# A change to a kernel

A Trainium2 kernel in raw Bass. Each change is traced through the code before it is run; then its result is given, and at the end why.

## The inputs

From the reference program:

~~~python
kernel_name = 'mk_gnn_ffn_d1_gnn_r8_9b7e7c'
~~~

The reference program's inputs, by name, type and shape:

~~~text
x: float32 [1250, 768]
src: int32 [21250]
dst: int32 [21250]
L0_gnn_W1: float32 [1024, 768]
L0_gnn_att_src1: float32 [8, 128]
L0_gnn_att_dst1: float32 [8, 128]
L0_gnn_b1: float32 [1024]
L0_gnn_W2: float32 [768, 1024]
L0_gnn_att_src2: float32 [1, 768]
L0_gnn_att_dst2: float32 [1, 768]
L0_gnn_b2: float32 [768]
L0_ffn_fc1_w: float32 [384, 768]
L0_ffn_fc1_b: float32 [384]
L0_ffn_fc2_w: float32 [768, 384]
L0_ffn_fc2_b: float32 [768]
L0_ffn_gate_pair: float32 [6, 2, 768]
L0_ffn_atom_in_w: float32 [5, 384, 768]
L0_ffn_atom_in_b: float32 [5, 384]
L0_ffn_atom_out_w: float32 [5, 768, 384]
L0_ffn_atom_out_b: float32 [5, 768]
L0_ffn_balance_bias: float32 [6, 2]
~~~

## The kernel

This version passes the check below. Parts that the changes do not touch are left out, as marked.

~~~python
from contextlib import ExitStack
import concourse.bass as bass
from concourse import mybir
F32 = mybir.dt.float32
F32R = mybir.dt.float32r
F16 = mybir.dt.float16
I32 = mybir.dt.int32
ACT = mybir.ActivationFunctionType
ALU = mybir.AluOpType
RMAX = bass.bass_isa.ReduceOp.max
N, D = 1250, 768
H, C = 8, 128
# ... lines 13 to 15 left out
NP = 125
NT = N // NP
NG = NT // 2
# ... lines 19 to 23 left out
NW = NT * SUB
# ... lines 25 to 61 left out
def ds(start, size):
    return bass.ds(start, size)
# ... lines 64 to 68 left out
def at(hh, k, lag):
    kk = k - lag
    return (kk // NG) % 2, kk % NG, 2 * NG * hh + kk, 2 * hh + kk // NG
# ... lines 72 to 75 left out
def gnn_ffn_kernel(nc, x, src_cols, dst_cols, dst_rows, W1, W1T, as1T, ad1T, b1c, W2, W2T, as2T, ad2T,
# ... lines 77 to 81 left out
    rden_d = nc.dram_tensor("reciprocal_scratch", (H, N), F32).ap()
    ctx = ExitStack()
    with ctx:
        def sb(name, shape, dt=F32, where=ctx):
            return where.enter_context(nc.sbuf_tensor(name, shape, dt))
        def sem(name):
            return ctx.enter_context(nc.semaphore(name))
        ident = sb("ident", [128, 128])
# ... lines 90 to 168 left out
        LC = sb("LC", [NP, NT, N])
        p1 = ExitStack()
        iota2 = sb("iota2", [CE, SUB * NP, 2], F16, p1)
        gcol = sb("gcol", [CE, COLS], F32, p1)
        r16 = sb("r16", [CE, COLS], F16, p1)
        g16 = [sb(f"g16_{p}", [CE, COLS], F16, p1) for p in range(2)]
        hotk = [sb(f"hotk{w}", [CE, TRIP, NP, 2], F16, p1) for w in range(SUB)]
        hotr = [sb(f"hotr{w}", [CE, TRIP, GW, 2], F16, p1) for w in range(SUB)]
        LCw = [sb(f"LCw{p}", [NP, SUB * GW], F32, p1) for p in range(2)]
        stats = [sb(f"stats{p}", [NP, 2, 6], F32, p1) for p in range(2)]
        mv = [sb(f"mv{p}", [NP, 2], F32, p1) for p in range(2)]
        var = [sb(f"var{p}", [NP, 1], F32, p1) for p in range(2)]
        rstd = sb("rstd", [NP, NT], F32, p1)
        nmr = [sb(f"nmr{p}", [NP, 1], F32, p1) for p in range(2)]
        xin = [sb(f"xin{p}", [NP, D], F32, p1) for p in range(2)]
        xn = [sb("xn0", [NP, D], F32, p1), None]
        w1_hi = sb("w1_hi", [128, KD, WH], F32R, p1)
        whole = ExitStack()
        w1_sb = sb("w1_sb", [128, KD, WH], F32, whole)
        whole.close()
        w1_lo = sb("w1_lo", [128, KD, WH], F32R, p1)
        xn[1] = sb("xn1", [NP, D], F32, p1)
        xT_hi = [sb(f"xT_hi{p}", [128, KD, NP], F32R, p1) for p in range(2)]
        whole = ExitStack()
        xT = [sb(f"xT{p}", [128, KD, NP], F32, whole) for p in range(2)]
        whole.close()
        xT_lo = [sb(f"xT_lo{p}", [128, KD, NP], F32R, p1) for p in range(2)]
        xT_first = sb("xT_first", [128, KD, NP], F32, p1)
        h1st = [sb(f"h1st{p}", [NP, HC], F32, p1) for p in range(2)]
        rows1 = sb("rows1", [H, 2, N], F32, p1)
        tile_rows = [sb(f"tile_rows{p}", [2 * H, NP], F32, p1) for p in range(2)]
        cols = [sb(f"cols{p}", [NP, 2 * H], F32, p1) for p in range(2)]
        p1.close()
        p3 = ExitStack()
        asb = [sb("asb0", [128, 2, N], F32, p3), None]
        L = [sb(f"L{r}", [NP, N], F32, p3) for r in range(4)]
        asb[1] = sb("asb1", [128, 2, N], F32, p3)
        nadh = [sb(f"nadh{q}", [NP, NT], F32, p3) for q in range(2)]
        mx = [sb(f"mx{q}", [NP, NT], F32, p3) for q in range(2)]
        nm = [sb(f"nm{q}", [NP, NT], F32, p3) for q in range(2)]
        den = [sb(f"den{q}", [NP, NT], F32, p3) for q in range(2)]
# ... lines 210 to 216 stand in the diff
        hT = sb("hT", [C, H, N], F32, p3)
        p3.close()
        p4 = ExitStack()
        w2_ctx = ExitStack()
        w2_hi = sb("w2_hi", [128, KC, D + 2], F32R, w2_ctx)
        w2_ctx.close()
        x2 = [sb(f"x2_{j}", [NP, D], F32, p4) for j in range(2)]
        fc1_sb = sb("fc1_sb", [128, KD, FH], F32, p4)
        fc2_sb = sb("fc2_sb", [128, KF, D], F32, p4)
        pad5 = sb("pad5", [128, 16], F32, p4)
        hi_ctx = ExitStack()
        h1Tt_hi = [sb(f"h1Tt_hi{p}", [C, H, NP], F32R, hi_ctx) for p in range(2)]
        hi_ctx.close()
        b2_sb = sb("b2_sb", [128, D], F32, p4)
        fc2b_sb = sb("fc2b_sb", [128, D], F32, p4)
        pad6 = sb("pad6", [128, 464], F32, p4)
        L5 = [sb(f"L5_{j}", [NP, N], F32, p4) for j in range(2)]
        LCt = sb("LCt", [NP, N], F32, p4)
        asb2 = sb("asb2", [NP, 2, N], F32, p4)
        h2_lo = sb("h2_lo", [NP, NT, D], F32R, p4)
        scr = sb("scr", [NCLS, D], F32, p4)
        as2c = [sb(f"as2c{p}", [NP, 1], F32, p4) for p in range(2)]
        mx5 = sb("mx5", [NP, 2], F32, p4)
        nm5 = sb("nm5", [NP, 2], F32, p4)
        den5 = sb("den5", [NP, 2], F32, p4)
        dn5 = sb("dn5", [NP, 2], F32, p4)
        rden5 = sb("rden5", [NP, 2], F32, p4)
        stats5 = [sb(f"stats5_{j}", [NP, 2, 6], F32, p4) for j in range(2)]
        mv5 = [sb(f"mv5_{j}", [NP, 2], F32, p4) for j in range(2)]
        var5 = [sb(f"var5_{j}", [NP, 1], F32, p4) for j in range(2)]
        rstd5 = [sb(f"rstd5_{j}", [NP, 1], F32, p4) for j in range(2)]
        atom_b = sb("atom_b", [128, NATOM * KF], F32, p4)
        tokT = sb("tokT", [128, KD, TOK], F32, p4)
        hid = sb("hid", [128, NATOM * KF, NCLS], F32, p4)
        pick = sb("pick", [128, NATOM, KF, NCLS], F32, p4)
        bal = sb("bal", [NCLS, 2], F32, p4)
        sq = sb("sq", [NCLS, 3], F32, p4)
        nr = sb("nr", [NCLS, 3], F32, p4)
        sr = sb("sr", [NCLS, 3], F32, p4)
        dots = sb("dots", [NCLS, 2], F32, p4)
        lg = [sb(f"lg{i}", [NCLS, 2], F32, p4) for i in range(4)]
        g1 = [sb(f"g1_{i}", [NCLS, 1], F32, p4) for i in range(6)]
        pad4 = sb("pad4", [128, 368], F32, p4)
        PT5_hi = sb("PT5_hi", [NP, NT, GW], F32R, p4)
        PT5_lo = sb("PT5_lo", [NP, NT, GW], F32R, p4)
        x2f = [sb(f"x2f{j}", [NP, D], F32, p4) for j in range(2)]
        y5 = [sb(f"y5_{j}", [NP, D], F32, p4) for j in range(2)]
        yT = sb("yT", [128, KD, 2, NP], F32, p4)
        pre = sb("pre", [128, 2 * PIECE], F32, p4)
        p4.close()
        bank = [ctx.enter_context(nc.psum_tensor(f"bank{b}", [128, 512], F32)) for b in range(8)]
        consts_made = sem("consts_made")
        att1_in, att_in, w1n_in, w2n_in, w2_in = (sem(n) for n in ("att1_in", "att_in", "w1n_in", "w2n_in", "w2_in"))
        w1_in = [sem(f"w1_in{i}") for i in range(KD // 2)]
        ffn_in, bias_in, edges_in = sem("ffn_in"), sem("bias_in"), sem("edges_in")
        attz_set = sem("attz_set")
        wattp, watt_done = sem("wattp"), sem("watt_done")
        w1_used, first_logits = sem("w1_used"), sem("first_logits")
        mean_step, sq_ready, h1_piece = (sem(n) for n in ("mean_step", "sq_ready", "h1_piece"))
        x_in = [sem(f"x_in{p}") for p in range(2)]
        stat_step, rstd_ready, xn_ready, xt_full, xT_ready = (
            sem(n) for n in ("stat_step", "rstd_ready", "xn_ready", "xt_full", "xT_ready"))
        logit_full, logit_rows, column_full, logit_done, h1_full, h1_out = (
            sem(n) for n in ("logit_full", "logit_rows", "column_full", "logit_done", "h1_full", "h1_out"))
        h1_stored = [sem(f"h1_stored{p}") for p in range(2)]
        rows_stored = sem("rows_stored")
        col_done, rows_full, rows_out = sem("col_done"), sem("rows_full"), sem("rows_out")
        span_step, span_turned, edge_step, plan_ready = (
            sem(n) for n in ("span_step", "span_turned", "edge_step", "plan_ready"))
        plan_step, g16_set = sem("plan_step"), sem("g16_set")
        hot_ready = [sem(f"hot_ready{w}") for w in range(SUB)]
        hot_used = [sem(f"hot_used{w}") for w in range(SUB)]
        cnt_full, ln_done, lc_done = (sem(n) for n in ("cnt_full", "ln_done", "lc_done"))
        lc_in = [sem(f"lc_in{g}") for g in range(NG)]
        lc_stored = [sem(f"lc_stored{p}") for p in range(2)]
        nmr_ready, asb_first = sem("nmr_ready"), sem("asb_first")
        as1c_out, row1_full, row1_out = sem("as1c_out"), sem("row1_full"), sem("row1_out")
        head_first = sem("head_first")
        head_in = [sem(f"head_in{q}") for q in range(2)]
# ... lines 296 to 304 stand in the diff
        lct_in, bo_in, t5_high = sem("lct_in"), sem("bo_in"), sem("t5_high")
        stt5, max5, nm5_ready, exp5 = sem("stt5"), sem("max5"), sem("nm5_ready"), sem("exp5")
        t5_full, t5_evac, y_full, y_evac = sem("t5_full"), sem("t5_evac"), sem("y_full"), sem("y_evac")
        dn5_done, rden5_done, agg5 = sem("dn5_done"), sem("rden5_done"), sem("agg5")
        x5_in, xb_done = sem("x5_in"), sem("xb_done")
        x2_done = [sem(f"x2_done{j}") for j in range(2)]
        ln_step, y_ready = sem("ln_step"), sem("y_ready")
        x2f_done = [sem(f"x2f_done{j}") for j in range(2)]
        hid_full, gelu_done, ffn_full = sem("hid_full"), sem("gelu_done"), sem("ffn_full")
        out_done = [sem(f"out_done{j}") for j in range(2)]
        out_stored = [sem(f"out_stored{j}") for j in range(2)]
        atom_in_sem = [sem(f"atom_in_sem{i}") for i in range(3)]
        atom_used, cls_in, hid_done = sem("atom_used"), sem("cls_in"), sem("hid_done")
        tokT_done, tok_saved, cand_read = sem("tokT_done"), sem("tok_saved"), sem("cand_read")
        pre_done, units_turned = sem("pre_done"), sem("units_turned")
        pick_zero, pick_done, gate_step, cls_done, cls_stored = (
            sem(n) for n in ("pick_zero", "pick_done", "gate_step", "cls_done", "cls_stored"))
        gate_exp, gate_root = sem("gate_exp"), sem("gate_root")
        w2_hi_done, w2_lo_done, tile_lo_done = sem("w2_hi_done"), sem("w2_lo_done"), sem("tile_lo_done")
        w1_hi_done, w1_lo_done, xT_lo_done = sem("w1_hi_done"), sem("w1_lo_done"), sem("xT_lo_done")
        powers_set, rstd5_ready = sem("powers_set"), sem("rstd5_ready")
        block = ctx.enter_context(nc.Block())
        @block.sync
        def _(sp):
            def load_x(t):
                for a, b in ROWS:
                    sp.dma_start(xin[t % 2][a:b, :], x[t * NP + a:t * NP + b, :]).then_inc(x_in[t % 2], 16)
            def store_lc(t):
                sp.wait_ge(lc_done, t + 1)
                flat = lc_d.rearrange("n m -> (n m)")[t * NP * N:(t + 1) * NP * N]
                for a, b in ROWS:
                    sp.dma_start(flat.rearrange("(w p r) -> p w r", w=SUB, p=NP)[a:b, :, :],
                                 LCw[t % 2][a:b, :].rearrange("p (w r) -> p w r", w=SUB)).then_inc(lc_stored[t % 2], 16)
            def load_lc(t):
                sp.wait_ge(lc_stored[t % 2], TWO * (t // 2 + 1))
                for a, b in ROWS:
                    sp.dma_start(LC[a:b, t, :], lc_d[t * NP + a:t * NP + b, :]).then_inc(lc_in[t // 2], 16)
            def load_w2n(k):
                sp.dma_start(w2n_sb[:, k, :], W2[k * 128:(k + 1) * 128, :]).then_inc(w2n_in, 16)
            for a, b in ((0, 80), (80, NS)):
# ... lines 345 to 357 left out
            sp.dma_start(b1_sb[:, :], b1c).then_inc(bias_in, 16)
            sp.dma_start(fc1b_sb[:, :], fc1b).then_inc(bias_in, 16)
            sp.wait_ge(sq_ready, 1)
            load_x(3)
            store_lc(0)
            for i in range(1, 8):
                store_lc(i)
                load_lc(i - 1)
            def load_features(q, h):
                for a, b in ROWS:
                    sp.dma_start(h1s[q][a:b, :, :], h1_d[:, ds(h * C, C)].rearrange("(s p) c -> p s c", p=NP)[a:b, :, :]
                                 ).then_inc(head_in[q], 16)
            def load_logits(q, h):
                row = row_d[ds(h, 1), :, :].rearrange("a b n -> a (b n)")
                sp.dma_start(asb[q][:, :, :].rearrange("p b n -> p (b n)"), row.to_broadcast([128, 2 * N])
                             ).then_inc(asb_in[q], 16)
            sp.wait_ge(rows_stored, 16)
            sp.wait_ge(cnt_full, NT)
            sp.dma_start(asb[0][:, :, 0:ROWN], row_d[0:1, :, 0:ROWN].to_broadcast([128, 2, ROWN])
                         ).then_inc(asb_first, 16)
            store_lc(8)
            load_lc(7)
            for p in range(2):
                sp.wait_ge(h1_stored[p], TWO * (NG - 1))
            sp.wait_ge(xn_ready, NT)
            for a, b in ROWS:
                sp.dma_start(h1s[0][a:b, 0:8, :], h1_d[0:FIRST, 0:C].rearrange("(s p) c -> p s c", p=NP)[a:b, :, :]
                             ).then_inc(head_first, 16)
            sp.wait_ge(h1_stored[0], TWO * NG)
            for a, b in ROWS:
                sp.dma_start(h1s[0][a:b, 8, :], h1_d[FIRST:FIRST + NP, 0:C][a:b, :]).then_inc(head_first, 16)
            store_lc(9)
            load_lc(8)
            for p in range(2):
                sp.wait_ge(h1_stored[p], TWO * NG)
            load_lc(9)
            sp.wait_ge(rows_stored, 32)
            sp.wait_ge(xt_full, NT)
            load_logits(1, 1)
            load_features(1, 1)
# ... lines 398 to 412 stand in the diff
            sp.dma_start(w2_sb[:, :, 0:D], W2T.rearrange("(k p) n -> p k n", p=128)).then_inc(w2_in, 16)
            def load_reciprocals(t):
                if t >= 2:
                    sp.wait_ge(scaled, t - 1)
# ... lines 417 to 425 stand in the diff
            sp.wait_ge(agg_out, NG * H)
            for p in range(2):
                sp.wait_ge(lc_stored[p], TWO * NG)
            def lc_load(n):
                if n > 0:
                    sp.wait_ge(max5, n)
                for a, b in ROWS:
                    sp.dma_start(LCt[a:b, :], lc_d[n * NP + a:n * NP + b, :]).then_inc(lct_in, 16)
            def out_store(i, j):
                first = NCLS if i == j == 0 else 0
                t = 2 * i + j
                sp.wait_ge(out_done[j], i + 1)
                for a, b in ((first, first + CUT), (first + CUT, NP)):
                    sp.dma_start(out[t * NP + a:t * NP + b, :], x2f[j][a:b, :]).then_inc(out_stored[j], 16)
            atoms = [(atom_inT, a) for a in range(NATOM)] + [(atom_outT, a) for a in range(NATOM)]
            def load_atom(s):
                which, a = atoms[s]
                if s >= 3:
                    sp.wait_ge(atom_used, s - 2)
                sp.dma_start(atom_w[s % 3][:, :].rearrange("p (k n) -> p k n", k=KD if s < NATOM else KF),
                             which[a].rearrange("(k p) n -> p k n", p=128)).then_inc(atom_in_sem[s % 3], 16)
            lc_load(0)
            sp.dma_start(atom_b[:, :], atom_inb).then_inc(cls_in, 16)
            for t in range(2, NT):
                load_reciprocals(t)
            lc_load(1)
            sp.wait_ge(h2_full, NT)
            lc_load(2)
            sp.dma_start(b2_sb[:, :], b2.to_broadcast([128, D])).then_inc(bias_in, 16)
            sp.dma_start(fc2b_sb[:, :], fc2b.to_broadcast([128, D])).then_inc(bias_in, 16)
            sp.dma_start(gp[:, :, :], gate_pair).then_inc(cls_in, 16)
            sp.dma_start(bal[:, :], balance).then_inc(cls_in, 16)
            sp.dma_start(fc1_sb[:, :, :], fc1T.rearrange("(k p) n -> p k n", p=128)).then_inc(ffn_in, 16)
            lc_load(3)
            for s in range(3):
                load_atom(s)
            sp.dma_start(fc2_sb[:, :, :], fc2T.rearrange("(k p) n -> p k n", p=128)).then_inc(ffn_in, 16)
            lc_load(4)
            sp.wait_ge(gate_step, 5)
            for r, rows in enumerate(([r for _, r in ATOM_SRC], [l for l, _ in ATOM_SRC])):
# ... lines 466 to 500 left out
        def _(pool):
            pool.memset(ident[:, :], 0.0).then_inc(consts_made, 1)
            pool.wait_ge(consts_made, 1)
            pool.affine_select(out=ident[:, :], in_=ident[:, :], compare_op=ALU.not_equal, fill=1.0,
# ... lines 505 to 566 left out
            pool.wait_ge(agg_out, NG * H)
# ... lines 568 to 579 left out
        def _(act):
# ... lines 581 to 595 left out
            def first_turned():
                act.wait_ge(xt_full, 1)
                act.copy(xT_first[:, 0:4, :], bank[3][:, 0:4 * NP].rearrange("p (k n) -> p k n", k=4))
                act.copy(xT_first[:, 4:6, :], bank[4][:, 0:2 * NP].rearrange("p (k n) -> p k n", k=2)
                         ).then_inc(xT_ready, 1)
            def rows_turned(t):
# ... lines 602 to 605 left out
                act.copy(xT[p][:, 0:4, :], bank[3][:, 0:4 * NP].rearrange("p (k n) -> p k n", k=4))
                act.copy(xT[p][:, 4:6, :], bank[4][:, 0:2 * NP].rearrange("p (k n) -> p k n", k=2))
                act.copy(xT_hi[p][:, 0:4, :], bank[3][:, 0:4 * NP].rearrange("p (k n) -> p k n", k=4))
                act.copy(xT_hi[p][:, 4:6, :], bank[4][:, 0:2 * NP].rearrange("p (k n) -> p k n", k=2)
                         ).then_inc(xT_ready, 1)
            def log_counts(t):
                act.wait_ge(cnt_full, t + 1)
                freed(act, lc_stored[t % 2], TWO * (t // 2))
                for b in range(3):
                    c0, c1 = b * 2 * GW, min((b + 1) * 2 * GW, SUB * GW)
                    last = act.activation(LCw[t % 2][:, c0:c1], bank[b][0:NP, 0:c1 - c0], ACT.Ln,
                                          bias=tiny[:, 0:1], scale=2.0)
                last.then_inc(ln_done, 1)
# ... lines 619 to 674 left out
            for k in range(KD):
                act.wait_ge(w1_in[k // 2], 16)
                act.copy(w1_hi[:, k, 0:HC], w1_sb[:, k, 0:HC]).then_inc(w1_hi_done, 1)
# ... lines 678 to 691 left out
                features_out(i - 1)
                if i in (2, 5):
                    log_counts({2: 1, 5: 5}[i])
                if i + 1 < NT:
                    rows_turned(i + 1)
                if i in (4, 7, 8):
                    log_counts({4: 4, 7: 8, 8: 9}[i])
                if i + 2 in CENTRED:
                    means(i + 2)
                    centre(i + 2)
                    if i + 4 < NT:
                        load_x(i + 4)
                elif i + 2 < NT:
                    normalise(i + 2)
                store_h1(i - 1)
                if FUSED <= i + 3 < NT:
                    means(i + 3)
                    squares(i + 3)
                if i in (2, 3, 5, 6):
                    log_counts({2: 2, 3: 3, 5: 6, 6: 7}[i])
            def exp(hh, k, first=False, last=False):
                if last:
                    return
                q, g, n, h = at(hh, k, 0)
                act.wait_ge(nm_ready, n + 1)
                for j in range(2):
                    r, t = (2 * k + j) % 4, 2 * g + j
                    e = act.activation(L[r][:, :], L[r][:, :], ACT.Exp, bias=nm[q][:, t:t + 1], scale=1.0,
                                       accum_out=den[q][:, t:t + 1])
                e.then_inc(exp_done, 1)
            def evac(hh, k, first=False, last=False):
                lag = 1
                if (first and k < lag) or (last and k - lag >= 2 * NG):
                    return
                q, g, n, h = at(hh, k, lag)
                for b in range(5):
                    act.wait_ge(tb_full, NG * n + b + 1)
                    if b == 0 and not (first and k - lag < 2):
                        act.wait_ge(agg_done, n + -1)
# ... lines 731 to 745 stand in the diff
                    return
                q, g, n, h = at(hh, k, lag)
                if first and k == lag:
                    for p in range(2):
                        act.wait_ge(h1_stored[p], TWO * NG)
                    act.wait_ge(rows_stored, 32)
                act.wait_ge(agg_done, n + 1)
                act.copy(hT[:, ds(h, 1), g * GW:(g + 1) * GW].rearrange("c h n -> c (h n)"),
                         bank[2 + (k - lag) % 2][:, 0:GW]).then_inc(agg_out, 1)
# ... lines 755 to 761 stand in the diff
                if k == 1:
                    features_out(NT - 1)
                    store_h1(NT - 1)
            with act.Fori(1, H // 2) as hh:
                for k in range(2 * NG):
                    step(hh, k)
            step(H // 2 - 1, 2 * NG, last=True)
            act.wait_ge(w2_in, 16)
            act.wait_ge(watt_done, 6)
            act.wait_ge(tb_full, NG * NG * H)
            act.wait_ge(stt_done, NT * H)
            def w2_higher(ks):
                for k in ks:
                    act.copy(w2_hi[:, k, :], w2_sb[:, k, :]).then_inc(w2_hi_done, 1)
            def finish(p, i):
                act.wait_ge(scaled, 2 * i + (p + 1))
                for h in range(H):
                    part = hT[:, h:h + 1, ds((2 * i + p) * NP, NP)].rearrange("c h n -> c (h n)")
                    r = act.activation(part, part, ACT.Relu, bias=b1_sb[:, h:h + 1], scale=1.0)
                r.then_inc(relu_done, 1)
            def tile_of_hT(p, i):
                freed(act, h2_full, 2 * i + (p - 1))
                act.wait_ge(relu_done, 2 * i + (p + 1))
                alone(act)
                act.copy(h1Tt_hi[p][:, :, :], hT[:, :, ds((2 * i + p) * NP, NP)]).then_inc(tile_ready, 1)
            def h2_out(p, i):
                act.wait_ge(h2_full, 2 * i + (p + 1))
                for b in range(2):
                    c = act.copy(h2_hi[:, ds(2 * i + p, 1), b * HALF:(b + 1) * HALF].rearrange("p t n -> p (t n)"),
                                 bank[2 * p + b][0:NP, 0:HALF])
                c.then_inc(h2a_done, 1)
            w2_higher(range(0, KC // 2))
            step(H // 2 - 1, 2 * NG + 1, last=True)
            w2_higher(range(KC // 2, KC))
            act.wait_ge(bias_in, 16 * 2)
            finish(0, 0)
            tile_of_hT(0, 0)
            step(H // 2 - 1, 2 * NG + 2, last=True)
            finish(1, 0)
# ... lines 801 to 804 left out
            act.wait_ge(agg_out, NG * H)
# ... lines 806 to 816 left out
            def evac_5(i, first=False):
                for b in range(5):
# ... lines 819 to 821 left out
                    act.copy(PT5_hi[:, 2 * b:2 * b + 2, :],
                             bank[T5BANK[i][b]][0:NP, 0:2 * GW].rearrange("p (s n) -> p s n", s=2)).then_inc(t5_high, 1)
            def ffn_5(i, tokens=False):
                for c in range(3):
                    act.wait_ge(y_full, 3 * i + c + 1)
                    act.copy(yT[:, 2 * c:2 * c + 2, :, :], bank[YBANK[c]][:, 0:2 * GW]
                             .rearrange("p (k j n) -> p k j n", k=2, j=2)).then_inc(y_evac, 1)
                if tokens:
                    act.wait_ge(y_evac, 3)
                    act.copy(tokT[:, :, :], yT[:, :, 0, 0:TOK]).then_inc(tokT_done, 1)
# ... lines 832 to 838 left out
            def units_out(part):
                for c in range(0, len(UNITS[part]), 4):
                    rows, at0 = TOK * min(4, len(UNITS[part]) - c), c // 4 * PIECE
                    last = act.copy(pre[0:rows, at0:at0 + PIECE], bank[7][0:rows, UNIT0 + at0:UNIT0 + at0 + PIECE])
                last.then_inc(pre_done, 1)
# ... lines 844 to 882 left out
        def _(pe):
            def keep_busy(count):
                for _ in range(count):
                    pe.transpose(bank[3][:, 0:128], ident[:, :], ident[:, :])
            def spans_turned():
# ... lines 888 to 890 left out
                pe.transpose(bank[2][0:2 * NW, 0:NS], vv[:, :], ident[0:NS, 0:NS]).then_inc(span_turned, 1)
                keep_busy(8)
                pe.wait_ge(span_step, 7)
                pe.transpose(bank[2][0:1, 128:128 + 2 * NW], vm[:, :], ident[0:2 * NW, 0:2 * NW]
                             ).then_inc(span_turned, 1)
            def end_of(hot, odd):
                return hot[:, ds(2 * odd, 1), :, ds(odd, 1)].rearrange("p q n j -> p (q n j)")
# ... lines 898 to 927 left out
            def turn(t):
# ... lines 929 to 931 left out
                for k in range(KD):
                    b, c = (3, k) if k < 4 else (4, k - 4)
                    mm = pe.transpose(bank[b][:, c * NP:(c + 1) * NP], xn[t % 2][:, k * 128:(k + 1) * 128],
                                      ident[0:NP, 0:NP])
# ... lines 936 to 945 left out
            def logit_columns(t):
# ... lines 947 to 949 left out
                pe.transpose(bank[5][0:NP, c0:c0 + 2 * H], tile_rows[t % 2][:, :], ident[0:2 * H, 0:2 * H]
                             ).then_inc(column_full, 1)
            def logit_turn(t):
# ... lines 953 to 957 left out
                pe.transpose(bank[4][0:H, TURNED:TURNED + NP], cols[t % 2][:, 0:H], ident[0:NP, 0:NP]
                             ).then_inc(rows_full, 1)
            def spread_last(j):
                pe.wait_ge(as1c_out, j + 1)
                pe.wait_ge(xT_ready, NT)
                if j == 0:
                    pe.wait_ge(h1_out, FUSED)
                    pe.transpose(bank[3][0:NP, NP:2 * NP], cols[ROWT % 2][:, 0:1].to_broadcast([NP, NP]), ident[0:NP, 0:NP])
                else:
                    pe.wait_ge(rows_out, FUSED)
                pe.transpose(bank[3 + j][0:NP, 0:NP], as1c[:, j:j + 1].to_broadcast([NP, NP]), ident[0:NP, 0:NP]
# ... lines 969 to 1041 left out
            for k in range(KD):
                mm = pe.transpose(bank[5][:, 256 + 2 * H * k:256 + 2 * H * (k + 1)], wrow1[:, k * 128:(k + 1) * 128],
                                  ident[0:2 * H, 0:2 * H])
# ... lines 1045 to 1066 left out
            def turn_bank(hh, k, b, first=False, last=False):
                lag = 1
                if (first and k < lag) or (last and k - lag >= 2 * NG):
                    return
                q, g, n, h = at(hh, k, lag)
                if b == 0:
                    pe.wait_ge(exp_done, n + 1)
                if first and k == lag and b == 3:
                    pe.wait_ge(row1_out, 1)
                if first and k == lag + 1 and b == 2:
                    pe.wait_ge(h1_out, NT)
                if b == 0 and not (first and k == lag):
                    pe.wait_ge(tb_evac, NG * n)
                if first and b == 4:
                    if k == lag:
                        pe.wait_ge(logit_done, NT - FUSED)
                    if k in (6, 8):
                        pe.wait_ge(watt_done, (4, 6)[k // 8])
                for s in range(2):
                    for j in range(2):
                        mm = pe.transpose(bank[turned_bank(first, k - lag, b)][0:NP, (2 * s + j) * NP:(2 * s + j + 1) * NP],
                                          L[(2 * (k - lag) + j) % 4][:, (2 * b + s) * NP:(2 * b + s + 1) * NP],
                                          ident[0:NP, 0:NP])
                mm.then_inc(tb_full, 1)
            def aggregate(hh, k, b, first=False, last=False):
                lag = 2
                if (first and k < lag) or (last and k - lag >= 2 * NG):
                    return
                q, g, n, h = at(hh, k, lag)
                if b == 0:
                    pe.wait_ge(tb_evac, NG * n + NG)
                    if first and k == lag:
                        pe.wait_ge(head_first, 2 * TWO)
                    elif g == 0:
                        pe.wait_ge(head_in[q], TWO * (hh + 1))
                    if not (first and k - lag < 2):
                        pe.wait_ge(agg_out, n + -1)
                if first and k == lag and b == 4:
                    pe.wait_ge(head_in[q], TWO * (hh + 1))
                for s in range(2 * b, 2 * b + 2):
                    mm = pe.matmul(bank[2 + (k - lag) % 2][:, 0:GW], h1s[q][:, s, :], PT[(k - lag) % 2][:, s, :],
# ... lines 1108 to 1128 stand in the diff
            for k in range(2 * NG):
                if k == 6:
                    pe.wait_ge(w2n_in, 16 * KD)
                    pe.wait_ge(att_in, 16 * 2)
                    pe.wait_ge(tb_evac, NG * (k - 1))
                    for m in range(KD):
                        for c in range(4):
                            mm = pe.matmul(bank[5][32 * c:32 * c + 2, 0:256], att2[:, :, m], w2n_sb[:, m, c * 256:(c + 1) * 256],
                                           start=(m == 0), stop=(m == KD - 1))
                    mm.then_inc(wattp, 1)
                if k == 8:
                    pe.wait_ge(tb_evac, NG * (k - 1))
                    for c in range(KC):
                        mm = pe.transpose(bank[5][:, 2 * c:2 * (c + 1)], wrow2[:, c * 128:(c + 1) * 128],
                                          ident[0:2, 0:2])
                    mm.then_inc(wattp, 1)
                step(0, k, first=True)
                if k == 1:
                    products(NT - 1, parts=(2,))
            with pe.Fori(1, H // 2) as hh:
                for k in range(2 * NG):
# ... lines 1150 to 1156 stand in the diff
                freed(pe, h2a_done, 2 * i + (p - 1))
                freed(pe, h2b_done, 2 * i + (p - 1))
                for part, (rows, weights, split) in enumerate(((h1Tt_hi, w2_hi, w2_hi_done), (h1Tt_hi, w2_lo, w2_lo_done),
                                                               (h1Tt_lo, w2_hi, None))):
                    if part == 2:
                        pe.wait_ge(tile_lo_done, 2 * i + (p + 1))
                    for k in range(KC):
                        if part < 2 and p == 0 and isinstance(i, int) and i == 0:
                            pe.wait_ge(split, k + 1)
                        for b, (c0, w) in enumerate(((0, HALF), (HALF, HALF + 2))):
                            mm = pe.matmul(bank[2 * p + b][0:NP, 0:w], rows[p][:, k, :], weights[:, k, c0:c0 + w],
                                           start=(part == 0 and k == 0), stop=(part == 2 and k == KC - 1))
                mm.then_inc(h2_full, 1)
            def spread_logits(p, i):
                pe.wait_ge(h2b_done, 2 * i + (p + 1))
                freed(pe, row_out, 2 * i + (p - 1))
                pe.transpose(bank[4 + p][0:NP, 0:NP], as2c[p][:, 0:1].to_broadcast([NP, NP]), ident[0:NP, 0:NP]
                             ).then_inc(row_full, 1)
            second_features(0, 0)
            pe.wait_ge(agg_out, NG * H)
            second_features(1, 0)
            spread_logits(0, 0)
            def second_tiles(i):
                second_features(0, i)
                spread_logits(1, i - 1 if isinstance(i, int) else i + -1)
                second_features(1, i)
                spread_logits(0, i)
            second_tiles(1)
            with pe.Fori(2, NG - 1) as i:
                second_tiles(i)
            pe.wait_ge(relu_done, NT)
            for k in range(KC):
                mm = pe.matmul(bank[6][0:NP, 0:GW], watt2[:, k, 0:1].to_broadcast([128, NP]), hT[:, k, N - GW:N],
                               start=(k == 0), stop=(k == KC - 1))
            mm.then_inc(row_full, 1)
            spread_logits(1, NG - 2)
            second_features(0, NG - 1)
            second_features(1, NG - 1)
            pe.wait_ge(row_out, NT - 1)
            def turn_5(i, b):
# ... lines 1197 to 1211 left out
                for s in range(2):
                    for j in range(2):
                        mm = pe.transpose(bank[T5BANK[i][b]][0:NP, (2 * s + j) * NP:(2 * s + j + 1) * NP],
                                          L5[j][:, (2 * b + s) * NP:(2 * b + s + 1) * NP], ident[0:NP, 0:NP])
                mm.then_inc(t5_full, 1)
            def turn_units(part):
                pe.wait_ge(pre_done, part + 1)
                for c in range(0, len(UNITS[part]), 4):
                    rows, at0 = TOK * min(4, len(UNITS[part]) - c), c // 4 * PIECE
                    mm = pe.transpose(bank[c // 4][:, 0:rows], pre[0:rows, at0:at0 + PIECE],
                                      ident[0:rows, 0:rows])
# ... lines 1223 to 1262 left out
            def turn_y(i):
                pe.wait_ge(y_ready, 2 * i + 2)
                for c in range(3):
# ... lines 1266 to 1271 left out
                    for kk in range(2):
                        for j in range(2):
                            k = 2 * c + kk
                            mm = pe.transpose(bank[YBANK[c]][:, (2 * kk + j) * NP:(2 * kk + j + 1) * NP],
                                              y5[j][:, k * 128:(k + 1) * 128], ident[0:NP, 0:NP])
# ... lines 1277 to 1359 left out
        def _(dve):
# ... lines 1361 to 1415 left out
            first, last = bank[2][0:1, 128:128 + NW], bank[2][0:1, 128 + NW:128 + 2 * NW]
# ... lines 1417 to 1428 left out
            then(dve.tensor_tensor(flat(need[0]), last, flat(sw), ALU.subtract))
# ... lines 1430 to 1449 left out
            def one_hots(t, aways, trips):
# ... lines 1451 to 1454 left out
                with dve.Fori(0, count) as c:
                    for w in range(SUB):
# ... lines 1457 to 1459 left out
                        dve.tensor_tensor(hotr[w][:, :, :, :],
                                          iota2[:, 0:GW, :].unsqueeze(1).to_broadcast([CE, TRIP, GW, 2]),
                                          r16[:, ds(2 * pair, 2 * TRIP)].rearrange("p (q j) -> p q j", j=2)
                                          .unsqueeze(2).to_broadcast([CE, TRIP, GW, 2]), ALU.is_equal)
                        dve.tensor_tensor(hotk[w][:, :, :, :],
                                          iota2[:, w * NP:(w + 1) * NP, :].unsqueeze(1).to_broadcast([CE, TRIP, NP, 2]),
                                          g16[t % 2][:, ds(2 * pair, 2 * TRIP)].rearrange("p (q j) -> p q j", j=2)
# ... lines 1467 to 1573 left out
            rows_of(2)
            column_scaled(1)
            mend(2)
            rows_lower(4)
            ahead = one_hots(4, *ahead)
            column_scaled(2)
            mend(3)
            for t in range(5, 8):
                ahead = one_hots(t, *ahead)
                rows_of(t - 2)
                column_scaled(t - 2)
                rows_lower(t)
                mend(t - 1)
            ahead = one_hots(8, *ahead)
            mend(7)
            rows_of(6)
            ahead = one_hots(9, *ahead)
            mend(8)
            column_scaled(6)
            column_scaled(FUSED - 1)
            mend(9)
            rows_of(FUSED - 1)
            logits_out()
            for t in range(FUSED, NT):
                logit_columns_out(t)
            rows_lower(FUSED)
            dve.wait_ge(cnt_full, NT)
            for j in range(2):
                row_last(j)
            dve.wait_ge(row1_out, 2)
            dve.wait_ge(logit_done, NT - FUSED)
            dve.wait_ge(cnt_full, NT)
            dve.wait_ge(xt_full, NT)
            def reciprocals(hh, k, first=False, last=False):
                lag = 1
                if (first and k < lag) or (last and k - lag >= 2 * NG):
                    return
                q, g, n, h = at(hh, k, lag)
                if g < NG - 1:
                    return
# ... lines 1614 to 1619 stand in the diff
                    return
                q, g, n, h = at(hh, k, 0)
                if g == 0:
                    if first and k == 0:
                        dve.wait_ge(asb_first, 16)
                    else:
                        dve.wait_ge(asb_in[q], 16 * (hh + q))
                    dve.tensor_copy(nadh[q][:, :], nad1[:, ds(h, 1), :].rearrange("p h t -> p (h t)")
                                    ).then_inc(nadh_done, 1)
                    dve.wait_ge(nadh_done, h + 1)
                for j in range(2):
                    r, t = (2 * k + j) % 4, 2 * g + j
                    if not (first and k < 2):
                        dve.wait_ge(tb_full, NG * n + -NG)
                    elif k == 1:
                        dve.wait_ge(lc_stored[0], TWO * NG)
                    dve.scalar_tensor_tensor(L[r][:, :], asb[q][0:NP, 1, :], nadh[q][:, t:t + 1], asb[q][0:NP, 0, :],
                                             ALU.add, ALU.max).then_inc(stt_done, 1)
                reciprocals(hh, k, first=first)
                for j in range(2):
                    r, t = (2 * k + j) % 4, 2 * g + j
                    dve.wait_ge(stt_done, 2 * n + (j + 1))
                    if first and k < NG and j == 0:
                        dve.wait_ge(lc_in[g], 2 * TWO)
                    alone(dve)
                    dve.tensor_tensor_reduce(out=L[r][:, :], in0=L[r][:, :], in1=LC[:, t, :], scale=1.0,
                                             scalar=-3e38, op0=ALU.add, op1=ALU.max,
                                             accum_out=mx[q][:, t:t + 1]).then_inc(max_done, 1)
                dve.wait_ge(max_done, 2 * n + 2)
                dve.tensor_scalar(nm[q][:, 2 * g:2 * g + 2], mx[q][:, 2 * g:2 * g + 2], FLOOR, -1.0,
                                  ALU.max, ALU.mult).then_inc(nm_ready, 1)
            def step(hh, k, **at_end):
                logits(hh, k, **at_end)
                if at_end.get("first") and k == 6:
                    wrow2_out()
                if at_end.get("first") and k == 8:
                    watt2_out()
            for k in range(2 * NG):
                step(0, k, first=True)
                if k == 0:
# ... lines 1660 to 1669 left out
            def scale(p, i):
                dve.wait_ge(rd_in[p], 16 * i + 16)
                dve.wait_ge(agg_out, NG * (H - 1) + 1 + i)
                part = hT[:, :, ds((2 * i + p) * NP, NP)]
                dve.tensor_tensor(part, part, rdT[p][:, :, :], ALU.mult).then_inc(scaled, 1)
            reciprocals(H // 2 - 1, 2 * NG, last=True)
# ... lines 1676 to 1681 left out
            def h2_out(p, i):
                t = 2 * i + p
                dve.wait_ge(h2a_done, t + 1)
                last = bank[2 * p + 1]
                dve.tensor_copy(as2c[p][:, :], last[0:NP, HALF:HALF + 1])
                dve.tensor_scalar(nad2[:, ds(t, 1)], last[0:NP, HALF + 1:HALF + 2], SLOPE - 1.0, None, ALU.mult)
                for b in range(2):
                    c = slice(b * HALF, (b + 1) * HALF)
                    s = dve.tensor_tensor(h2_lo[:, ds(t, 1), c].rearrange("p t n -> p (t n)"), bank[2 * p + b][0:NP, 0:HALF],
                                          h2_hi[:, ds(t, 1), c].rearrange("p t n -> p (t n)").bitcast(F32), ALU.subtract)
                s.then_inc(h2b_done, 1)
            def row_of(source, count, start, width):
                dve.wait_ge(row_full, count)
                dve.tensor_copy(asb2[:, 0, ds(start, width)], source[0:NP, 0:width])
                dve.tensor_scalar(asb2[:, 1, ds(start, width)], source[0:NP, 0:width], SLOPE, None, ALU.mult
# ... lines 1697 to 1699 left out
            def tile_lower(p, i):
                dve.wait_ge(tile_ready, 2 * i + (p + 1))
                dve.tensor_tensor(h1Tt_lo[p][:, :, :], hT[:, :, ds((2 * i + p) * NP, NP)],
# ... lines 1703 to 1729 left out
            def reciprocals_5(i):
# ... lines 1731 to 1733 left out
                dve.reciprocal(rden5[:, :], dn5[:, :]).then_inc(rden5_done, 1)
# ... lines 1735 to 1793 left out
            def gate_logits():
# ... lines 1795 to 1805 left out
                link(dve.reciprocal(lg[1][:, :], lg[0][:, :]))
# ... lines 1807 to 1810 left out
            def gate_weights():
                dve.wait_ge(gate_exp, 1)
                link(dve.tensor_reduce(g1[1][:, :], lg[2][:, :], mybir.AxisListType.X, ALU.add))
                link(dve.reciprocal(g1[2][:, :], g1[1][:, :]))
# ... lines 1815 to 1928 left out
~~~

## The check

Each version is built for the chip and then run in the instruction-level simulator with its race detector on. The run must end, and the outputs must be finite and agree with the reference within bounds. A version can fail by a data race, a semaphore race, a deadlock, NaN or inf, wrong values, a read of memory that it has not written, or a refusal by the build. The simulator fills memory that was never written with NaN and refuses most reads of bytes that still belong to an earlier tile.

## Change 1, to the kernel above

~~~diff
--- before.py
+++ after.py
@@ -210,7 +210,7 @@
         dn = [sb(f"dn{q}", [NP, NT], F32, p3) for q in range(2)]
         rden = [sb(f"rden{q}", [NP, NT], F32, p3) for q in range(2)]
         h1s = [sb(f"h1s{q}", [NP, NT, C], F32, p3) for q in range(2)]
-        rrow = sb("rrow", [NT, H, NP + 3], F32, p3)
+        pad2 = sb("pad2", [128, H * (NP + 3)], F32, p3)
         wrow2 = sb("wrow2", [2, HC], F32, p3)
         pad3 = sb("pad3", [128, 4064], F32, p3)
         PT = [sb(f"PT{s}", [NP, NT, GW], F32, p3) for s in range(2)]
@@ -296,9 +296,9 @@
         asb_in = [sem(f"asb_in{q}") for q in range(2)]
         nadh_done, stt_done, max_done, nm_ready = (sem(n) for n in ("nadh_done", "stt_done", "max_done", "nm_ready"))
         exp_done, tb_full, tb_evac, agg_done = (sem(n) for n in ("exp_done", "tb_full", "tb_evac", "agg_done"))
-        dn_done, rden_ready, rden_turned, rden_rows = (
-            sem(n) for n in ("dn_done", "rden_ready", "rden_turned", "rden_rows"))
-        agg_out, rden_stored, scaled, relu_done = (sem(n) for n in ("agg_out", "rden_stored", "scaled", "relu_done"))
+        dn_done, rden_ready = sem("dn_done"), sem("rden_ready")
+        agg_out, scaled, relu_done = (sem(n) for n in ("agg_out", "scaled", "relu_done"))
+        rden_stored = [sem(f"rden_stored{q}") for q in range(2)]
         rd_in = [sem(f"rd_in{p}") for p in range(2)]
         tile_ready, h2_full, h2a_done, h2b_done = (sem(n) for n in ("tile_ready", "h2_full", "h2a_done", "h2b_done"))
         row_full, row_out = sem("row_full"), sem("row_out")
@@ -398,15 +398,15 @@
             sp.wait_ge(wattp, 1)
             for k in range(KD):
                 load_w2n(k)
-            def store_reciprocals(h):
-                sp.wait_ge(rden_rows, h + 1)
-                sp.dma_start(rden_d[ds(h, 1), :].rearrange("a (t n) -> (a t) n", t=NT),
-                             rrow[:, ds(h, 1), 0:NP].rearrange("t a n -> t (a n)")).then_inc(rden_stored, 16)
+            def store_reciprocals(h, q):
+                sp.wait_ge(rden_ready, h + 1)
+                sp.dma_start(rden_d[ds(h, 1), :].rearrange("a (t n) -> n (a t)", t=NT), rden[q][:, :],
+                             allow_slow_non_contiguous=True).then_inc(rden_stored[q], 16)
             with sp.Fori(0, H // 2 - 1) as hh:
                 for q in range(2):
                     sp.wait_ge(stt_done, NT * (2 * hh + q) + NT)
                     load_logits(q, 2 * hh + q + 2)
-                    store_reciprocals(2 * hh + q)
+                    store_reciprocals(2 * hh + q, q)
                     sp.wait_ge(agg_done, NG * (2 * hh + q) + NG)
                     load_features(q, 2 * hh + q + 2)
             sp.wait_ge(wattp, 3)
@@ -417,9 +417,10 @@
                 sp.dma_start(rdT[t % 2][:, :, :], rden_d.rearrange("(a h) n -> a h n", a=1)[:, :, t * NP:(t + 1) * NP]
                              .to_broadcast([C, H, NP])).then_inc(rd_in[t % 2], 16)
             for h in range(H - 2, H):
-                store_reciprocals(h)
+                store_reciprocals(h, h % 2)
             sp.wait_ge(max_done, NT * H)
-            sp.wait_ge(rden_stored, 16 * H)
+            for q in range(2):
+                sp.wait_ge(rden_stored[q], 16 * H // 2)
             for t in range(2):
                 load_reciprocals(t)
             sp.wait_ge(agg_done, NG * H)
@@ -731,15 +732,6 @@
                     act.copy(PT[(k - lag) % 2][:, 2 * b:2 * b + 2, :],
                              bank[turned_bank(first, k - lag, b)][0:NP, 0:2 * GW].rearrange("p (s n) -> p s n", s=2)
                              ).then_inc(tb_evac, 1)
-            def rows_out_of(hh, k, first=False, last=False):
-                lag = 1
-                if (first and k < lag) or (last and k - lag >= 2 * NG):
-                    return
-                q, g, n, h = at(hh, k, lag)
-                if g < NG - 1:
-                    return
-                act.wait_ge(rden_turned, h + 1)
-                act.copy(rrow[:, ds(h, 1), 0:NP].rearrange("t a n -> t (a n)"), bank[4][0:NT, 0:NP]).then_inc(rden_rows, 1)
             def sums_out(hh, k, first=False, last=False):
                 lag = 3
                 if (first and k < lag) or (last and k - lag >= 2 * NG):
@@ -755,7 +747,6 @@
             def step(hh, k, **at_end):
                 evac(hh, k, **at_end)
                 exp(hh, k, **at_end)
-                rows_out_of(hh, k, **at_end)
                 sums_out(hh, k, **at_end)
             for k in range(2 * NG):
                 step(0, k, first=True)
@@ -1108,21 +1099,9 @@
                                    start=(s == 0), stop=(s == NT - 1))
                 if b == 4:
                     mm.then_inc(agg_done, 1)
-            def turn_reciprocals(hh, k, first=False, last=False):
-                lag = 1
-                if (first and k < lag) or (last and k - lag >= 2 * NG):
-                    return
-                q, g, n, h = at(hh, k, lag)
-                if g < NG - 1:
-                    return
-                pe.wait_ge(rden_ready, h + 1)
-                if not (first and q == 0):
-                    pe.wait_ge(rden_rows, h)
-                pe.transpose(bank[4][0:NT, 0:NP], rden[q][:, :], ident[0:NP, 0:NP]).then_inc(rden_turned, 1)
             def step(hh, k, **at_end):
                 for b in range(5):
                     turn_bank(hh, k, b, **at_end)
-                turn_reciprocals(hh, k, **at_end)
                 for b in range(5):
                     aggregate(hh, k, b, **at_end)
             pe.wait_ge(ln_done, NT)
@@ -1150,7 +1129,6 @@
                     step(hh, k)
             for k in range(2 * NG, 2 * NG + 2):
                 step(H // 2 - 1, k, last=True)
-            pe.wait_ge(rden_rows, H)
             pe.wait_ge(tb_evac, NG * NG * H)
             def second_features(p, i):
                 pe.wait_ge(tile_ready, 2 * i + (p + 1))
@@ -1614,6 +1592,8 @@
                 dve.wait_ge(exp_done, n + 1)
                 dve.tensor_scalar(dn[q][:, :], den[q][:, :], EPS, None, ALU.add).then_inc(dn_done, 1)
                 dve.wait_ge(dn_done, h + 1)
+                if not first:
+                    dve.wait_ge(rden_stored[q], 16 * hh)
                 dve.reciprocal(rden[q][:, :], dn[q][:, :]).then_inc(rden_ready, 1)
             def logits(hh, k, first=False, last=False):
                 if last:
~~~

### Trace

Step 1. The diff in order.
- `rrow` [NT, H, NP + 3] becomes `pad2` [128, H * (NP + 3)].
- Semaphores `rden_turned` and `rden_rows` go. `rden_stored` becomes a pair.
- SP: `store_reciprocals(h, q)` waits on `rden_ready` and stores `rden[q]` to `rden_d` transposed. Both call sites pass q.
- SP: the wait before `load_reciprocals` becomes 16 * H // 2 on each of the pair.
- ScalarE: `rows_out_of` and its call go (bank 4 to `rrow`).
- TensorE: `turn_reciprocals`, its call and `pe.wait_ge(rden_rows, H)` go.
- VectorE: before the reciprocal, `if not first: dve.wait_ge(rden_stored[q], 16 * hh)`.

Step 2. Space and names. The old tile takes H * (NP + 3) = 1024 fp32 per partition, 4096 bytes, and the new pad takes the same. Addresses after it do not move. No printed line uses `rrow` after the change. Whether left-out lines already use the name `pad2` cannot be seen. The semaphore count falls from three to two.

Step 3. Is the new store legal? The source is `rden[q][:, :]`, [125, 10], partitions from dim 0. The destination `"a (t n) -> n (a t)"` is [125, 10] with element steps 1 and 125, since NP = 125 and t * 125 + n is the node index. `rden[q][n, t]` lands at node t * 125 + n, which is the same placement as the old transpose gave. Each run is one 4-byte element, so there are 1250 data descriptors; the slowest dim is 125, so k = 5 engines get 250 each, far below the 65,535 limit that the Trainium skill gives in its DMA page. It is slow, and `allow_slow_non_contiguous=True` asks for it.

Step 4. Does SP read `rden[q]` after it is written? `dve.reciprocal(rden[q][:, :], dn[q][:, :]).then_inc(rden_ready, 1)` runs once per head in head order, and SP waits `rden_ready, h + 1`. Head 0 gives value 1, head 1 gives value 2. The read follows its writer. The final waits are 16 * 8 // 2 = 64 on each semaphore, and each gets heads {0,2,4,6} or {1,3,5,7}, four stores, 64. These counts agree.

Step 5. The removed blocks. `rden_turned` and `rden_rows` had increments and waits only in the removed lines among those printed. The removed transpose was the printed use of `bank[4][0:NT, 0:NP]` in this phase, so its wait guarded a tile that no longer has a reader or writer. `rrow` has none either. `pe.wait_ge(tb_evac, NG * NG * H)` still stands before `second_features`. Nothing printed is left waiting on a deleted name.

Step 6. Overwriting `rden[q]` while an earlier store still reads it is what the new wait should prevent. How many stores on slot q must have ended when head h is written? For head h on slot q = h % 2, the earlier heads on that slot number h // 2, so the correct count is 16 * (h // 2). The code waits for 16 * hh, so hh must be compared with h // 2 at each call.

Step 7. The calls run with lag 1: `at(hh, k, lag)` gives kk = k - 1, q = (kk // 5) % 2, g = kk % 5, h = 2 * hh + kk // 5, and `if g < NG - 1: return` leaves only g = 4.
- In the first block, hh = 0, k = 5: kk = 4, q = 0, h = 0, `first` is true, no wait. k = 0 returns by `first and k < lag`. k = 10 is not run there, so head 1 is not handled in the first block.
- In the loop, k = 5: kk = 4, q = 0, h = 2 * hh. Earlier stores number hh. For hh = 1 the wait is 16, met by head 0; for hh = 3 it is 48, met by heads 0, 2, 4. This is correct.
- At the tail, `reciprocals(H // 2 - 1, 2 * NG, last=True)`: hh = 3, kk = 9, q = 1, h = 7. Earlier stores are heads 1, 3, 5, which give 48 = 16 * 3. This is correct.
- In the loop, k = 0: kk = -1, and -1 // 5 = -1, so q = (-1) % 2 = 1, g = 4, h = 2 * hh - 1. Earlier stores on slot 1 number hh - 1, but the wait is for 16 * hh.

Step 8. What happens at hh = 1, k = 0? The head is 1, the first write of `rden[1]`. VectorE waits `rden_stored[1] >= 16`. The only increment of `rden_stored[1]` is the store of an odd head, and the first of those is `store_reciprocals(1, 1)`. That store waits `rden_ready >= 2`. At this point `rden_ready` is 1, from head 0; the second increment belongs to the `dve.reciprocal` that stands right behind the blocked wait in VectorE's order. Each waits on the other.

Step 9. Could VectorE reach that place at all, and could something else free it? Before it, `logits(1, 0)` waits `asb_in[0] >= 16 * (1 + 0)`, met by `load_logits(0, 2)`, which SP issues once `stt_done` reaches 10. SP then stores head 0 on `rden_ready >= 1`, loads features after `agg_done >= 5`, waits `stt_done >= 20` (reached at k = 9 of the first block), loads logits for head 3, and stops at the store of head 1. The loop header of VectorE is in left-out lines, but the printed tail handles only head 7, and heads 1, 3 and 5 can come only from k = 0 of that loop. No other printed line increments `rden_stored[1]` or `rden_ready`.

Step 10. Does a race come earlier? Up to that point the only new memory access is the read of `rden[0]` for head 0, ordered by `rden_ready`. Its next write, head 2, lies beyond the stall. Stores of different heads write different rows of `rden_d`. Nothing found precedes the stall.

Step 11. Weighing. The store, its placement and its final counts hold. The wait `16 * hh` is one store too many whenever the lag carries an odd head into the next trip, and at hh = 1 it asks for the completion of the store of the value not yet computed. VectorE and SP should stop for ever there on every schedule, with TensorE and ScalarE stopping behind them. The forecast is a deadlock; a duplicate pad name or another build refusal is the small remaining risk.

Verdict before the run: it deadlocks (chance of passing: 2 in 100).

### Result

The version deadlocked.

~~~text
DeadlockException: Deadlock detected!
simulate(): machine quiescent with 10 timeline(s) still parked — deadlock:
  Core 0: DVE waits for SP, SP waits for DVE.
  The program has branches, so an instruction said to be still to come may never run.
  Core 0: DVE is stuck at I-8948 (Reciprocal, kernel.py:1597): rden_stored1 (Sem189) is 0 and must be >= 16. SP I-218 (DMACopy, kernel.py:403) would add 16, but comes 1 instruction after I-9876, where SP is stuck; 1 more instruction would add to it.
  Core 0: SP is stuck at I-9876 (FusedRegOps, just before kernel.py:403): rden_ready (Sem184) is 1 and must be >= 2. DVE I-8948 (Reciprocal, kernel.py:1597) would add 1, but DVE is stuck at it; 2 more instructions would add to it.
  Core 0: ACT is stuck at I-1076 (Activation, kernel.py:720): nm_ready (Sem178) is 10 and must be >= 11. DVE I-8962 (TensorScalarPtr, kernel.py:1629) would add 1, but comes 9 instructions after I-8948, where DVE is stuck; 9 more instructions would add to it.
  Core 0: PE is stuck at I-4992 (RegisterAlu, just before kernel.py:1078): exp_done (Sem179) is 10 and must be >= 11. ACT I-1077 (Activation, kernel.py:720) would add 1, but comes 1 instruction after I-1076, where ACT is stuck; 9 more instructions would add to it.
  Core 0: PL is stuck at I-444 (Event
~~~

## Trying a fix

Steps 7 and 8 found this: I-8948 is the reciprocal of head 1, held at `rden_stored1` 0 of 16, and SP holds at `rden_ready` 1 of 2. A repair can count earlier stores per slot, `hh - 1` at `k == 0` and `hh` elsewhere.

~~~diff
--- before.py
+++ after.py
@@ -1594,5 +1594,5 @@
                 dve.wait_ge(dn_done, h + 1)
                 if not first:
-                    dve.wait_ge(rden_stored[q], 16 * hh)
+                    dve.wait_ge(rden_stored[q], 16 * (hh + (k - lag) // (2 * NG)))
                 dve.reciprocal(rden[q][:, :], dn[q][:, :]).then_inc(rden_ready, 1)
             def logits(hh, k, first=False, last=False):
~~~

`(k - lag) // (2 * NG)` is -1 at k = 0 and 0 at k = 5 and at the tail's k = 10. Heads 1, 3, 5, 7 then wait for 0, 16, 32, 48, and heads 2, 4, 6 for 16, 32, 48, each one store per earlier head on the slot. The register-held zero should pass at once. The remaining risk is an ordering that the removed `rden_rows` chain gave to tiles in left-out lines; the printed reuse has waits of its own. Chance of passing: 86 in 100.

The patched version passed the check.

The run confirms that the corrected count ends the deadlock and that the whole version passes; it was not run on a chip. The patch cures the fault: each head waits for exactly the earlier stores on its slot. It keeps every part of the change, including the wait that makes VectorE's rewrite of `rden[q]` depend on SP's store two heads earlier. No printed line shows the same slip elsewhere.

## Why change 1 failed

The rule comes from the code: with two slots, h // 2 earlier stores exist on the slot of head h, and a reuse wait may ask for no more than those. Before the change the store read `rrow`, which has a row for each head, so no reciprocal overwrote a store's source; the slot itself was read by a TensorE transpose, which precedes the `tb_full` increments that VectorE later awaits.

A chip would hang too, since both semaphore waits are unsatisfiable (not run).

The trace in hindsight. The forecast of a deadlock was right. Steps 7 and 8 decided it, and they hold on recounting, as do the counts at k = 5 and at the tail.

Step 9 had the loop header of VectorE in left-out lines. The result settles that doubt: DVE is stuck at the Reciprocal, and `nm_ready` at 10 places it in the first trip after the ten steps of the first block. Step 2 left open whether `pad2` was already a name in left-out lines; the build got past it. The store's placement and its final counts (steps 3 and 4) stand unchanged in the patched version, which passed.

To carry over. When a reuse wait is added inside a lagged pipeline step, compute its count from the lagged index (here h), not from the loop variable alone, and try the trip where the lag reaches back into the previous iteration: the wait must never need the store of the value about to be written.
